# A change to a kernel

A Trainium2 kernel in raw Bass. Each change is traced through the code before it is run; then its result is given, and at the end why.

## The inputs

From the reference program:

~~~python
kernel_name = 'mk_adaln_d1_jaxref_r8_82b8c5'
_drawn_inputs = setup_inputs
def setup_inputs(seed: int=0):
    np.random.seed(seed)
    _w = jnp.asarray
    def _L0_attn_setup():
        import jax, jax.numpy as jnp
        import numpy as np
        NUM_HEADS = 16
        HEAD_DIM = 64
        NEG_INF = -1000000000.0
        def rotary_embedding(x, seq_len, head_dim):
            positions = jnp.arange(seq_len)
            dim_pairs = jnp.arange(0, head_dim, 2)
            freqs = 1.0 / 10000.0 ** (dim_pairs / head_dim)
            angles = positions[:, None] * freqs[None, :]
            cos = jnp.cos(angles)[:, None, :]
            sin = jnp.sin(angles)[:, None, :]
            x1 = x[..., ::2]
            x2 = x[..., 1::2]
            out1 = x1 * cos - x2 * sin
            out2 = x1 * sin + x2 * cos
            return jnp.stack([out1, out2], axis=-1).reshape(x.shape)
        key = jax.random.key(seed)
        k1, k2, k3 = jax.random.split(key, 3)
        batch, seq_len, embed_dim = (2, 256, 128)
        x = jax.random.normal(k1, (batch, seq_len, embed_dim), dtype=jnp.float32)
        W_qkv = jax.random.normal(k2, (embed_dim, 3 * NUM_HEADS * HEAD_DIM), dtype=jnp.float32) * 0.02
        W_out = jax.random.normal(k3, (NUM_HEADS * HEAD_DIM, embed_dim), dtype=jnp.float32) * 0.02
        return {'x': x, 'W_qkv': W_qkv, 'W_out': W_out}
    _L0_attn_in = _L0_attn_setup()
    def _L0_ffn_setup():
        import jax, jax.numpy as jnp
        import numpy as np
        B, S, H, E, K, I = (4, 256, 128, 8, 2, 512)
        GATE_EPS = 1e-06
        LN_EPS = 1e-05
        key = jax.random.key(seed)
        k0, k1, k2, k3 = jax.random.split(key, 4)
        x = jax.random.normal(k0, (B, S, H), jnp.float32)
        gate_w = jax.random.normal(k1, (E, H), jnp.float32) * np.float32(np.sqrt(2.0 / (H + E)))
        expert_bias = jnp.zeros((E,), jnp.float32)
        w_up = jax.random.normal(k2, (E, I, H), jnp.float32) * np.float32(np.sqrt(2.0 / (H + I)))
        w_down = jax.random.normal(k3, (E, H, I), jnp.float32) * np.float32(np.sqrt(2.0 / (H + I)))
        return {'x': x, 'gate_w': gate_w, 'expert_bias': expert_bias, 'w_up': w_up, 'w_down': w_down}
    _L0_ffn_in = _L0_ffn_setup()
    _L0_c = _w((lambda *s: np.random.randn(*s).astype(np.float32) * 0.05)(8, 128))
    _L0_wmod = _w((lambda *s: np.random.randn(*s).astype(np.float32) * 0.05)(128, 6 * 128) * 128 ** (-0.5))
    _d = {'L0_attn_x': _L0_attn_in['x'], 'L0_attn_W_qkv': _L0_attn_in['W_qkv'], 'L0_attn_W_out': _L0_attn_in['W_out'], 'L0_ffn_gate_w': _L0_ffn_in['gate_w'], 'L0_ffn_expert_bias': _L0_ffn_in['expert_bias'], 'L0_ffn_w_up': _L0_ffn_in['w_up'], 'L0_ffn_w_down': _L0_ffn_in['w_down'], 'L0_c': _L0_c, 'L0_wmod': _L0_wmod}
    _x0 = _d['L0_attn_x']
    _d['L0_attn_x'] = jax.random.normal(jax.random.fold_in(jax.random.key(seed), 1), (8, 512, 128), dtype=_x0.dtype)
    del _x0
    return _d
def setup_inputs(seed=0):
    import zlib
    import numpy as np
    out = dict(_drawn_inputs(seed))
    spreads = {'L0_ffn_expert_bias': (0.0, 0.1)}
    factors = {'L0_attn_W_qkv': 5.764, 'L0_attn_W_out': 6.161}
    for name, (base, spread) in spreads.items():
        noise = np.random.default_rng([zlib.crc32(name.encode()), seed]).standard_normal(out[name].shape)
        drawn = base * np.exp(spread * noise) if base else spread * noise
        out[name] = jnp.asarray(drawn.astype(out[name].dtype))
    for name, factor in factors.items():
        out[name] = (out[name] * factor).astype(out[name].dtype)
    return out
~~~

## The kernel

This version passes the check below. Parts that the changes do not touch are left out, as marked.

~~~python
from contextlib import ExitStack
import concourse.bass as bass
from concourse import mybir
F32 = mybir.dt.float32
F32R = mybir.dt.float32r
I32 = mybir.dt.int32
ACT = mybir.ActivationFunctionType
ALU = mybir.AluOpType
AX = mybir.AxisListType
P = 128
B, S, E = 8, 512, 128
NT = B * S // P
# ... lines 13 to 17 left out
NX, I = 8, 512
# ... lines 19 to 21 left out
NQ = NT // 4
GROUPS = ((0, NQ), (NQ, NT))
WH = NX * I // 2
ROW = E + 2 * NX
NTL = 2 * NT * P // S + NX - 1
REGION = B * S + S
SLOTS = NX * REGION + S
CONST = NT + P + 3 * NX + NX * NX + NTL
# ... lines 30 to 44 left out
def adaln_kernel(nc, x_in, w_qkv, w_out, gate_w, expert_bias, w_up, w_down, c_t, w_mod,
                 cos_in, sin_in, ident_in, tri_in, rank_in, const_in, out, xs, ys):
    ctx = ExitStack()
    with ctx:
        def sem(name):
            return ctx.enter_context(nc.semaphore(name))
        def sb(scope, name, shape, dt=F32):
            return scope.enter_context(nc.sbuf_tensor(name, shape, dt))
        ps = ctx.enter_context(nc.psum_tensor("ps", [P, 8, 512], F32))
        x_all = sb(ctx, "x_all", [P, NT, E])
        h_hi = sb(ctx, "h_hi", [P, NT * P], F32R)
        four = sb(ctx, "four", [P, 4, 2 * S])
        rows4 = sb(ctx, "rows4", [B, 4, E])
        ident = sb(ctx, "ident", [P, P])
        stats = sb(ctx, "stats", [P, NT, 6])
        mean = sb(ctx, "mean", [P, NT])
        rstd = sb(ctx, "rstd", [P, NT])
        tmp = sb(ctx, "tmp", [P, 4, NT])
# ... lines 63 to 67 left out
        d_fill, d_xs, s_fill, v_acc = (sem(n) for n in ("d_fill", "d_xs", "s_fill", "v_acc"))
# ... lines 69 to 160 left out
        every = sb(rt, "every", [P, P])
# ... lines 162 to 182 left out
        def columns(first_, count):
            return const[:, first_:first_ + count]
        tok2, upper = columns(0, NT), columns(NT, P)
        base0, steps, expert = (columns(NT + P + NX * i, NX) for i in range(3))
        upto = columns(NT + P + 3 * NX, NX * NX).rearrange("p (a b) -> p a b", a=NX)
        number = columns(NT + P + 3 * NX + NX * NX, NTL)
# ... lines 189 to 235 left out
        def r_norm(e, b, half):
            if half == 0:
                e.wait_ge(r_fac, b + 1)
                if due(b - 1):
                    e.wait_ge(d_xs, 16 * 2 * TB * (b - 1))
# ... lines 241 to 247 left out
        def r_features(e, b):
            e.wait_ge(r_xh, b + 1)
            for t in range(TB):
                mm = e.transpose(ps[:, BANK_R, t * P:(t + 1) * P], rows[b % 2][:, t, 0:E], ident[:])
# ... lines 252 to 259 left out
        def r_back(e, b):
            e.wait_ge(r_ht, b + 1)
            for t in range(TB):
                mm = e.transpose(ps[:, BANK_R, t * P:(t + 1) * P], ht2[:, t * P:(t + 1) * P], ident[:])
# ... lines 264 to 333 left out
        def r_tails(e, b):
# ... lines 335 to 340 left out
            if due(b - 1):
                e.wait_ge(d_xs, 16 * 2 * TB * (b - 1))
# ... lines 343 to 354 left out
        def r_places(e, b):
# ... lines 356 to 359 left out
            e.matmul(ps[:, BANK_R, NX:(TB + 1) * NX], every[:], cum[:].rearrange("p t x -> p (t x)"), start=False,
# ... lines 361 to 373 left out
        def r_slots(e, b):
# ... lines 375 to 380 left out
            if due(b - 1):
                e.wait_ge(d_xs, 16 * 2 * TB * (b - 1))
            e.tensor_copy(slots[b % 2][:].rearrange("p t k -> p k t"), at3[:]).then_inc(r_slot, 1)
        def r_scatter(e, b, first_, last):
# ... lines 385 to 388 left out
            for k in range(first_, last):
                e.indirect_dma_start(xs, bass.IndirectOffsetOnAxis(slots[b % 2][:, k // 2, k % 2:k % 2 + 1], 0),
                                     rows[b % 2][:, k // 2, :], None).then_inc(d_xs, 16)
# ... lines 392 to 465 left out
        def n_stats(e):
            tile_stats(e, NQ, NT)
            group_begin(e, s_dve, first_tick, 1, s_st, s_var)
        def n_factors(e):
            group_end(e, s_dve, first_tick, 1, s_root)
            n = slice(NQ, NT)
            e.scalar_tensor_tensor(out=minus1[:, n], in0=mean[:, n], scalar=-1.0, in1=rstd[:, n],
                                   op0=ALU.mult, op1=ALU.mult).then_inc(n_fac, 1)
        def n_rows(e, i, b, half):
            if half == 0:
                e.wait_ge(n_fac, 1)
                if due(i - 2):
                    e.wait_ge(d_xs, 16 * 2 * TB * (i - 2))
# ... lines 479 to 485 left out
        def n_turn(e, i):
            e.wait_ge(n_xh, i + 1)
            for t in range(TB):
                mm = e.transpose(ps[:, BANK_R, t * P:(t + 1) * P], rows[(i + 1) % 2][:, t, 0:E], ident[:])
# ... lines 490 to 527 left out
        h_lo = sb(att, "h_lo", [P, NT * P], F32R)
# ... lines 529 to 550 left out
        with ExitStack() as ph:
# ... lines 552 to 563 left out
            with nc.Block() as block:
                @block.sync
                def _(e):
# ... lines 567 to 584 left out
                def _(e):
                    e.dma_start(wm[:], w_mod).then_inc(d_m, 16)
                    e.dma_start(ident[:], ident_in).then_inc(d_i, 16)
# ... lines 588 to 607 left out
                def _(e):
# ... lines 609 to 616 left out
                    for b in range(B):
                        mm = e.matmul(ps[:, 4 + b // TB, b % TB * E:(b % TB + 1) * E],
                                      ident[0:B, b:b + 1].to_broadcast([B, P]), rows4[:, 0, :], start=True, stop=True)
                    mm.then_inc(s_gb, 1)
                    for b in range(FIRST):
# ... lines 622 to 625 left out
                        for t in range(TB):
                            mm = e.transpose(ps[:, b % 2, t * P:(t + 1) * P], xh[:, b % 2, t, :], ident[:])
                        mm.then_inc(s_tr, 1)
                @block.vector
                def _(e):
# ... lines 631 to 674 left out
                def _(e):
# ... lines 676 to 678 left out
                    e.memset(every[:], 1.0).then_inc(r_ones, 1)
# ... lines 680 to 685 left out
        with ExitStack() as ph:
# ... lines 687 to 773 left out
            def pe_turn_prob(e, q, u):
# ... lines 775 to 787 left out
                for unit in READ[u]:
                    for kk in range(TILES[unit // 2] + 1):
                        mm = e.transpose(ps[:, PT + at % 2, at_block * P:(at_block + 1) * P],
                                         prob[:, unit, kk * P:(kk + 1) * P], ident[:])
                        at_block += 1
                mm.then_inc(p_t, 1)
            def pe_turn_sum(e, q):
                e.wait_ge(a_rep, q.n + 1)
                e.wait_ge(v_tk, min(q.n + 3, STEPS))
                for i in range(TB):
                    mm = e.transpose(ps[:, W1, i * P:(i + 1) * P],
                                     rrep[:, i, :, :].rearrange("p j f -> p (j f)"), ident[:])
# ... lines 800 to 1033 left out
            def pool_slot(e, i, c):
                q0, _, q2 = pairs(i, c)
# ... lines 1036 to 1070 left out
            with nc.Block() as block:
                @block.sync
                def _(e):
                    all_slots(e, sp_slot)
                @block.tensor
                def _(e):
                    all_slots(e, pe_slot)
                @block.scalar
                def _(e):
# ... lines 1080 to 1084 left out
                def _(e):
# ... lines 1086 to 1089 left out
                def _(e):
# ... lines 1091 to 1099 left out
        with ExitStack() as ph:
# ... lines 1101 to 1105 left out
            y2 = plain[:, 0:NT * 2 * E].rearrange("p (n k f) -> p n k f", k=2, f=E)
            z = plain[:, NT * 2 * E:NT * 2 * E + B * S].rearrange("p (a t f) -> p a t f", a=B, f=E)
            minus = sb(ph, "minus", [P, NT])
            HALVES = 2
            NH2 = NT // HALVES
# ... lines 1111 to 1172 left out
            raw.append(hf[:].rearrange("p a t -> p (a t)"))
            raw.append(yy[:].rearrange("p a t -> p (a t)"))
            def weight(q):
                half = slice(NX // 2 * (q % 2), NX // 2 * (q % 2 + 1))
                return (raw[q].rearrange("p (x i) -> p x i", i=I), wall[:, half, 2 * (q // 2), :],
                        wall[:, half, 2 * (q // 2) + 1, :])
            def high(e, q):
                raw_, hi, lo = weight(q)
                e.wait_ge(d_e[q], 16)
                e.copy(hi, raw_).then_inc(s_whi, 1)
            def low(e, q):
                raw_, hi, lo = weight(q)
                e.wait_ge(s_whi, q + 1)
                e.tensor_tensor(lo, raw_, hi, op=ALU.subtract).then_inc(s_wlo, 1)
            def bank(e, q):
                e.wait_ge(d_e[q], 16)
                if q == 3:
                    e.wait_ge(r_base, B + 1)
                e.copy(ps[:, 4 * q - 8:4 * q - 4, :], raw[q].rearrange("p (a t) -> p a t", t=S)).then_inc(s_bank, 1)
            def low_of_bank(e, q):
                raw_, hi, lo = weight(q)
                e.wait_ge(s_whi, q + 1)
                e.wait_ge(s_bank, q - 1)
                e.tensor_tensor(lo, ps[:, 4 * q - 8:4 * q - 4, :], hi, op=ALU.subtract).then_inc(s_wlo, 1)
            def tile_table(e):
                done, tick = r_t, Count()
                full, heads, ends = (many[:, i, :] for i in range(3))
                which, before, row, col = (tiles[:, i, :] for i in range(4))
                def by_tile(a):
                    return a.unsqueeze(1).to_broadcast([P, NTL, NX])
                def by_expert(a):
                    return a.unsqueeze(2).to_broadcast([P, NTL, NX])
                e.wait_ge(r_base, B + 1)
                e.tensor_tensor(full, base[:], base0, op=ALU.subtract).then_inc(done, 1)
                e.wait_ge(done, tick.after(1))
                e.tensor_tensor(cross[:], full.unsqueeze(2).to_broadcast([P, NX, NX]),
                                steps.unsqueeze(1).to_broadcast([P, NX, NX]), op=ALU.is_gt).then_inc(done, 1)
                e.wait_ge(done, tick.after(1))
                e.tensor_reduce(heads, cross[:], AX.X, ALU.add).then_inc(done, 1)
                e.wait_ge(done, tick.after(1))
                e.tensor_tensor(cross[:], upto, heads.unsqueeze(1).to_broadcast([P, NX, NX]),
                                op=ALU.mult).then_inc(done, 1)
                e.wait_ge(done, tick.after(1))
                e.tensor_reduce(ends, cross[:], AX.X, ALU.add).then_inc(done, 1)
                e.wait_ge(done, tick.after(1))
                e.tensor_tensor(begun[:, 0], by_expert(number), by_tile(ends), op=ALU.is_ge).then_inc(done, 1)
                e.wait_ge(done, tick.after(1))
                e.tensor_tensor(begun[:, 1], begun[:, 0], by_tile(heads), op=ALU.mult).then_inc(done, 1)
                e.tensor_reduce(which, begun[:, 0], AX.X, ALU.add).then_inc(done, 1)
                e.wait_ge(done, tick.after(2))
                e.tensor_reduce(before, begun[:, 1], AX.X, ALU.add).then_inc(done, 1)
                e.tensor_scalar(col, which, NX - 1.0, None, ALU.min).then_inc(done, 1)
                e.wait_ge(done, tick.after(2))
                e.tensor_tensor(row, number, before, op=ALU.subtract).then_inc(done, 1)
                e.tensor_tensor(pick[:], by_expert(col), by_tile(expert), op=ALU.is_equal).then_inc(done, 1)
                e.tensor_scalar(table[:, 0, :], col, 4.0 * I, None, ALU.mult).then_inc(done, 1)
                e.wait_ge(done, tick.after(3))
                e.tensor_scalar(row, row, float(S), None, ALU.mult).then_inc(done, 1)
                e.tensor_scalar(which, which, float(REGION), None, ALU.mult).then_inc(done, 1)
                e.wait_ge(done, tick.after(2))
                e.tensor_tensor(row, row, which, op=ALU.add).then_inc(done, 1)
                e.wait_ge(done, tick.after(1))
                e.tensor_scalar(table[:, 1, :], row, float(NX * REGION), None, ALU.min).then_inc(v_table, 1)
            LATE = [(B, c) for c in range(4, 8)] + [(B + 1, c) for c in range(8)] + [(B + 2, c) for c in range(2)]
            NG = NTL * IC
            LAG = 3
            wt = [sb(ph, f"wt{p}", [P, 4, I], F32R) for p in range(3)]
            xg = sb(ph, "xg", [P, 3, TB, ROW])
            xt_hi = sb(ph, "xt_hi", [P, 2, S], F32R)
            xt_lo = sb(ph, "xt_lo", [P, 2, S], F32R)
            hh = sb(ph, "hh", [P, 4, S], F32R)
            hl = sb(ph, "hl", [P, 4, S], F32R)
            mine = sb(ph, "mine", [P, TB, 2, NX])
            to = sb(ph, "to", [P, 4, TB, 2])
            to_i = sb(ph, "to_i", [P, 4, TB], I32)
            gated = sb(ph, "gated", [P, TB, E])
            (p_x, p_up, p_dn, p_ty, a_xh, a_ge, a_hi, a_y, v_xl, v_hi, v_lo, v_mine, v_to, v_idx, v_y, v_g,
             d_wt0, d_wt1, d_wt2, d_xg0, d_xg1, d_xg2, d_ys0, d_ys1, d_ys2, d_ys3) = (
                sem("d_" + n) for n in (
                    "px", "up", "dn", "ty", "axh", "ge", "ahi", "ay", "vxl", "vhi", "vlo", "vmine", "vto", "vidx", "vy",
# ... lines 1253 to 1258 stand in the diff
                    e.wait_ge(v_xl, j)
                for t in range(TB):
                    mm = e.transpose(ps[:, bank_x, t * P:(t + 1) * P], xg[:, j % 3, t, 0:E], ident[:])
                mm.then_inc(p_x, 1)
            def pe_up(e, g):
                j, c = divmod(g, IC)
                if c == 0:
                    e.wait_ge(d_wt[j % 3], 16 * (j // 3 + 1))
                    e.wait_ge(v_xl, j + 1)
                if due(g - 3):
                    e.wait_ge(a_ge, g - 3)
                o, w = ps[:, g % 4, :], slice(c * P, (c + 1) * P)
                up_hi, up_lo = wt[j % 3][:, 0, w], wt[j % 3][:, 1, w]
                e.matmul(o, up_hi, xt_hi[:, j % 2, :], start=True, stop=False)
                e.matmul(o, up_hi, xt_lo[:, j % 2, :], start=False, stop=False)
                e.matmul(o, up_lo, xt_hi[:, j % 2, :], start=False, stop=True).then_inc(p_up, 1)
            def pe_down(e, g):
                j, c = divmod(g, IC)
                e.wait_ge(v_lo, g + 1)
                if c == 0 and due(j - 1):
                    e.wait_ge(a_y, j - 1)
                o, w = ps[:, bank_y + j % 2, :], slice(c * E, (c + 1) * E)
                dn_hi, dn_lo = wt[j % 3][:, 2, w], wt[j % 3][:, 3, w]
                e.matmul(o, dn_hi, hh[:, g % 4, :], start=(c == 0), stop=False)
                e.matmul(o, dn_hi, hl[:, g % 4, :], start=False, stop=False)
                e.matmul(o, dn_lo, hh[:, g % 4, :], start=False, stop=(c == IC - 1)).then_inc(p_dn, 1)
            def pe_y(e, j):
                e.wait_ge(a_y, j + 1)
                if due(j):
                    e.wait_ge(v_y, j)
                for t in range(TB):
                    mm = e.transpose(ps[:, bank_t, t * P:(t + 1) * P], yt[:, j % 2, t * P:(t + 1) * P], ident[:])
                mm.then_inc(p_ty, 1)
            def act_x(e, j):
                e.wait_ge(p_x, j + 1)
                if due(IC * (j - 1)):
                    e.wait_ge(p_up, IC * (j - 1))
                e.copy(xt_hi[:, j % 2, :], ps[:, bank_x, :]).then_inc(a_xh, 1)
            def act_y(e, j):
                e.wait_ge(p_dn, IC * (j + 1))
                if due(j - 1):
                    e.wait_ge(p_ty, j - 1)
                e.copy(yt[:, j % 2, :], ps[:, bank_y + j % 2, :]).then_inc(a_y, 1)
            def dve_x(e, j):
                e.wait_ge(a_xh, j + 1)
                e.tensor_tensor(xt_lo[:, j % 2, :], ps[:, bank_x, :], xt_hi[:, j % 2, :], op=ALU.subtract).then_inc(v_xl, 1)
            def dve_to(e, j):
                e.wait_ge(d_xg[j % 3], 16 * (j // 3 + 1))
                if due(j):
                    e.wait_ge(v_to, j)
                tail = xg[:, j % 3, :, E:ROW].rearrange("p t (x k) -> p t k x", k=2)
                e.tensor_tensor(mine[:], tail, pick[:, j, :].unsqueeze(1).unsqueeze(1).to_broadcast([P, TB, 2, NX]),
                                op=ALU.mult).then_inc(v_mine, 1)
                e.wait_ge(v_mine, j + 1)
                if due(j - 3):
                    e.wait_ge(d_ys[j % 4], 16 * TB * (j // 4))
                e.tensor_reduce(to[:, j % 4], mine[:], AX.X, ALU.add).then_inc(v_to, 1)
                e.wait_ge(v_to, j + 1)
                e.tensor_copy(to_i[:, j % 4, :], to[:, j % 4, :, 1]).then_inc(v_idx, 1)
            def dve_y(e, j):
                e.wait_ge(p_ty, j + 1)
                if due(j - 1):
                    e.wait_ge(d_ys[(j - 2) % 4], 16 * TB * ((j - 2) // 4 + 1))
                e.tensor_tensor(y4[:, j % 2], ps[:, bank_t, :].rearrange("p (t f) -> p t f", t=TB),
                                to[:, j % 4, :, 0:1].to_broadcast([P, TB, E]), op=ALU.mult).then_inc(v_y, 1)
            def over(b):
                return gb[:, b:b + 1, :].to_broadcast([P, TB, E])
            def dve_residual(e, b):
                n = slice(b * TB, (b + 1) * TB)
                if due(b):
                    e.wait_ge(v_g, 2 * b)
                e.tensor_tensor(gated[:], h_hi[:, b * S:(b + 1) * S].bitcast(F32).rearrange("p (t f) -> p t f", t=TB), over(b),
                                op=ALU.mult).then_inc(v_g, 1)
                e.wait_ge(v_g, 2 * b + 1)
                e.tensor_tensor(x_all[:, n, :], x_all[:, n, :], gated[:], op=ALU.add).then_inc(v_g, 1)
            def copy_weights(e, j, col):
                e.dma_start(wt[j % 3][:].rearrange("p k i -> p (k i)").bitcast(F32),
                            wall[:].rearrange("p x k i -> p (x k i)")[:, bass.ds(col, 4 * I)].bitcast(F32))\
                    .then_inc(d_wt[j % 3], 16)
            def mark_ends(e, first_, last):
                e.wait_ge(v_ended, 1)
                for x in range(first_, last):
                    end = e.value_load(ended[0:1, x:x + 1], min_val=x * REGION, max_val=x * REGION + B * S)
                    e.dma_start(xs[bass.ds(end, S), :].rearrange("(p t) f -> p t f", t=TB),
                                fill[:].unsqueeze(1).to_broadcast([P, TB, ROW])).then_inc(d_fill, 16)
            with nc.Block() as block:
                @block.sync
                def _(e):
                    sp_raw(e, 2)
                    sp_raw(e, 3)
                    for i, c in LATE:
                        route_sp(e, i, c)
                    mark_ends(e, 0, NX // 2)
                    e.wait_ge(v_table, 1)
                    for j in range(NTL):
                        col = e.value_load(table[0:1, 0, j:j + 1], min_val=0, max_val=(NX - 1) * 4 * I)
                        row = e.value_load(table[0:1, 1, j:j + 1], min_val=0, max_val=NX * REGION)
                        if j == 0:
                            e.wait_ge(s_wlo, 4)
                            copy_weights(e, j, col)
                            e.wait_ge(d_xs, 16 * 2 * NT)
                            e.wait_ge(d_fill, 16 * (NX + 1))
                        if due(j - 2):
                            e.wait_ge(p_x, j - 2)
                            e.wait_ge(v_idx, j - 2)
                        e.dma_start(xg[:, j % 3].rearrange("p t f -> p (t f)"),
                                    xs[bass.ds(row, S), :].rearrange("(p t) f -> p (t f)", t=TB)).then_inc(d_xg[j % 3], 16)
                        if due(j - 2):
                            e.wait_ge(p_dn, IC * (j - 2))
                        if j:
                            copy_weights(e, j, col)
                    load_results(e)
                    ov = out.rearrange("(n p) f -> p n f", p=P)
                    for b in range(B):
                        n = slice(b * TB, (b + 1) * TB)
                        e.wait_ge(v_out[b // PER], b % PER + 1)
                        e.dma_start(ov[:, n, :], x_all[:, n, :]).then_inc(d_out, 16)
                    e.wait_ge(d_out, 16 * B)
                @block.tensor
                def _(e):
                    for b in range(B):
                        mm = e.matmul(ps[:, b // TB, b % TB * E:(b % TB + 1) * E],
                                      ident[0:B, b:b + 1].to_broadcast([B, P]), rows4[:, 3, :], start=True, stop=True)
                    mm.then_inc(s_gb, 1)
# ... lines 1383 to 1390 stand in the diff
                            pe_up(e, g)
                            if g % IC == 0 and g // IC + 1 < NTL:
                                pe_x(e, g // IC + 1)
                        if 0 <= g - LAG < NG:
                            pe_down(e, g - LAG)
                        q = g - LAG - 2
                        if q >= 0 and q % IC == IC - 1:
                            pe_y(e, q // IC)
                @block.scalar
                def _(e):
                    high(e, 0)
                    high(e, 1)
                    e.wait_ge(s_gb, 1)
                    e.copy(gb[:].rearrange("p b f -> p (b f)"),
                           ps[:, 0:2, :].rearrange("p b f -> p (b f)")).then_inc(s_gbc, 1)
                    for i, c in LATE:
                        route_act_part(e, i, c, 0)
                        route_act_part(e, i, c, 1)
                        route_act(e, i, c)
                        if (i, c) == (B + 1, 0):
                            high(e, 2)
                    bank(e, 2)
                    high(e, 3)
                    bank(e, 3)
                    mark_ends(e, NX // 2, NX)
                    act_x(e, 0)
                    for g in range(NG + LAG + 2):
                        if g < NG:
                            e.wait_ge(p_up, g + 1)
                            if due(g - 3):
                                e.wait_ge(v_lo, g - 3)
                            e.activation(hf[:, g % 4, :], ps[:, g % 4, :], ACT.Gelu).then_inc(a_ge, 1)
                            if g % 2:
                                e.wait_ge(a_ge, g + 1)
                                if due(g - 3):
                                    e.wait_ge(p_dn, g - 3)
                                e.copy(hh[:, g % 4, :], hf[:, g % 4, :]).then_inc(a_hi, 1)
                            if g % IC == 1 and g // IC + 1 < NTL:
                                act_x(e, g // IC + 1)
                        q = g - LAG - 1
                        if q >= 0 and q % IC == IC - 1:
                            act_y(e, q // IC)
                    for g in range(HALVES):
                        end_norm(e, g)
                @block.vector
                def _(e):
                    for i, c in LATE:
                        if (i, c) == (B + 1, 0):
                            e.wait_ge(r_fac, B)
                            low(e, 0)
                            low(e, 1)
                        route_dve(e, i, c)
                        route_cum(e, i, c)
                        route_dve_last(e, i, c)
                    e.wait_ge(r_base, B + 1)
                    e.tensor_copy(ended[:], base[:]).then_inc(v_ended, 1)
                    low_of_bank(e, 2)
                    tile_table(e)
                    low_of_bank(e, 3)
                    e.wait_ge(s_gbc, 1)
                    e.wait_ge(d_h2, 16 * B)
                    dve_x(e, 0)
                    dve_to(e, 0)
                    for g in range(NG + LAG + 3):
                        if g < NG:
                            if due(g - 3):
                                e.wait_ge(p_dn, g - 3)
                            if g % 2:
                                e.wait_ge(a_hi, g // 2 + 1)
                            else:
                                e.wait_ge(a_ge, g + 1)
                                e.tensor_copy(hh[:, g % 4, :], hf[:, g % 4, :]).then_inc(v_hi, 1)
                                e.wait_ge(v_hi, g // 2 + 1)
                            e.tensor_tensor(hl[:, g % 4, :], hf[:, g % 4, :], hh[:, g % 4, :],
                                            op=ALU.subtract).then_inc(v_lo, 1)
                            if g % IC == 1 and g // IC + 1 < NTL:
                                dve_x(e, g // IC + 1)
                            if g % IC == 2 and g // IC + 1 < NTL:
                                dve_to(e, g // IC + 1)
                            if g % IC == 3 and g // IC < B:
# ... lines 1471 to 1490 left out
                def _(e):
# ... lines 1492 to 1502 left out
def kernel(L0_attn_x, L0_attn_W_qkv, L0_attn_W_out, L0_ffn_gate_w, L0_ffn_expert_bias, L0_ffn_w_up, L0_ffn_w_down,
# ... lines 1504 to 1517 left out
    arrays = {
# ... lines 1519 to 1530 left out
        "ident": np.eye(P, dtype=np.float32),
# ... lines 1532 to 1535 left out
    consts = [2.0 * (k[:, None] + P * np.arange(NT)[None, :]), np.triu(np.ones((P, P)), 1)]
# ... lines 1537 to 1548 left out
~~~

## The check

Each version is built for the chip and then run in the instruction-level simulator with its race detector on. The run must end, and the outputs must be finite and agree with the reference within bounds. A version can fail by a data race, a semaphore race, a deadlock, NaN or inf, wrong values, a read of memory that it has not written, or a refusal by the build. The simulator fills memory that was never written with NaN and refuses most reads of bytes that still belong to an earlier tile.

## Change 1, to the kernel above

~~~diff
--- before.py
+++ after.py
@@ -1253,6 +1253,9 @@
                     "vg", "wt0", "wt1", "wt2", "xg0", "xg1", "xg2", "ys0", "ys1", "ys2", "ys3"))
             d_wt, d_xg, d_ys = (d_wt0, d_wt1, d_wt2), (d_xg0, d_xg1, d_xg2), (d_ys0, d_ys1, d_ys2, d_ys3)
             bank_y, bank_t, bank_x = 4, 6, 7
+            def keep_busy(e, bank_, count):
+                for _ in range(count):
+                    e.matmul(ps[:, bank_, 0:P], ident[:], every[:], start=True, stop=True)
             def pe_x(e, j):
                 e.wait_ge(d_xg[j % 3], 16 * (j // 3 + 1))
                 if due(j):
@@ -1383,8 +1386,14 @@
                     for i, c in LATE:
                         spare_read(e, i, c - 1)
                         route_pe(e, i, c)
+                        if (i, c) == (B, 6):
+                            keep_busy(e, 4, 13)
+                        if (i, c) == (B + 1, 2):
+                            keep_busy(e, 5, 8)
                     e.wait_ge(s_gbc, 1)
                     e.wait_ge(s_wlo, 4)
+                    e.wait_ge(d_xs, 16 * 2 * NT)
+                    keep_busy(e, 0, 7)
                     pe_x(e, 0)
                     for g in range(NG + LAG + 3):
                         if g < NG:
~~~

### Trace

1. The diff, hunk by hunk.
- Hunk 1 adds `keep_busy`: `count` matmuls of `ident[:]` by `every[:]` into `ps[:, bank_, 0:P]`, with no wait and no increment.
- Hunk 2 adds calls on TensorE: 13 into bank 4 after slot `(B, 6)`, 8 into bank 5 after `(B + 1, 2)`, then `e.wait_ge(d_xs, 16 * 2 * NT)` and 7 into bank 0 ahead of `pe_x(e, 0)`.

2. Operands. `ident` is F32 [128, 128], loaded by `e.dma_start(ident[:], ident_in)`. `every` is [128, 128] with the default F32, set by `e.memset(every[:], 1.0)`. Both are written in the first printed phase, and TensorE already reads both in `r_back` and `r_places`. The output is 128 fp32 columns, 512 bytes, inside one bank. The operands are legal and written.

3. The new wait. NT = 8 × 512 / 128 = 32, so the target is 1024. `r_scatter` adds 16 per scatter; the waits `16 * 2 * TB * (b - 1)` imply 2 × TB = 8 scatters per batch, so 8 × 8 × 16 = 1024. This is the full count, the value SyncE waits for at j = 0, so no partial set of completions meets it. Can a scatter depend on TensorE work after the wait? All `route_pe` calls come before it, and `pe_x(e, 0)` already needs `d_xg[0]`, whose DMA SyncE issues behind the same `d_xs` wait. No cycle is added.

4. Bank 0, its earlier users. The `gb` matmuls fill banks 0 and 1; ScalarE copies `ps[:, 0:2, :]` and raises `s_gbc`, which TensorE waits for. `bank(e, 2)` writes `4 * 2 - 8 : 4 * 2 - 4`, banks 0 to 3, and `low_of_bank(e, 2)` reads them. `s_wlo` counts `low` 0, `low` 1, `low_of_bank` 2, `low_of_bank` 3, all on VectorE, so 4 is the total. Does a filler overwrite raw weights still to be read? `e.wait_ge(s_wlo, 4)` stands above the call, and `low_of_bank` itself waits on `s_bank`, so both accesses are finished.

5. Bank 0, its next user. `pe_up(e, 0)` writes `ps[:, 0, :]` with `start=True` over all 512 columns. The Trainium skill, page "PSUM — Partial Sum Buffer", states that matmuls start and complete in program order and that a first matmul clears the bank's bits and overwrites. The ones left by the fillers vanish. The Gelu read waits on `p_up`, raised by a later matmul, hence after the fillers.

6. Banks 4 and 5 against `bank(e, 3)`. ScalarE writes `4 * 3 - 8 : 4 * 3 - 4`, banks 4 to 7. Nothing signals the fillers directly. Is that write ordered behind them? For q = 3 the line `e.wait_ge(r_base, B + 1)` precedes it, and ScalarE has run every `route_act` of `LATE` first. `LATE` continues after `(9, 2)` with `(9, 3)` to `(9, 7)`, `(10, 0)`, `(10, 1)`. An increment on a routing matmul issued in one of those slots covers both filler runs by in-order completion. `r_places` forms the places with a matmul of `every` and `cum`, and `bank(e, 3)` also overwrites banks 6 and 7, so the `r_base` wait fits the role of marking the end of routing's PSUM use. The slot in which the last routing matmul is issued, and the increment of `r_base`, are left out. The printed lines show no break, but the order for bank 5 is not fully shown.

7. Banks 4 and 5 against routing. Is `BANK_R` 4 or 5? Its value, `spare_read` and the `route_*` bodies are left out. Were it either, a filler would overwrite columns 0 to 127 while another engine reads them. No printed access in this block names bank 4 or 5 during `LATE`; `bank(e, 2)` takes banks 0 to 3 without the `r_base` wait, which places routing somewhere in 4 to 7.

8. Later use of 4 and 5. The fillers change only written-bits and bytes that ScalarE replaces; `low_of_bank(e, 3)` reads plain data behind `s_bank >= 2`. `pe_down` opens bank 4 at g = 0 and bank 5 at g = 4 with `start=(c == 0)`, and for the last tile, j = 22, bank 4 again; each group starts clean. No semaphore count moves.

9. Weighing. Bank 0 closes on `s_wlo >= 4` and `s_gbc >= 1`; the new wait is a full count without a cycle; values are untouched. No fault follows from the printed lines. The riskiest access is the run of 8 into bank 5 against ScalarE's copy in `bank(e, 3)`, closed by `e.wait_ge(r_base, B + 1)` provided a routing matmul follows slot `(9, 2)`. A PSUM race there or on `BANK_R` is possible only. The forecast is a pass.

Verdict before the run: it passes the check (chance of passing: 62 in 100).

### Result

The version passed the check. It also gave the right result on a Trainium2 chip.

## Why change 1 passed

A near version failed with a semaphore race:

~~~text
SemaphoreRace: PE (I-15551) waits for semaphore $110 d_xs >= 944, which can be met by Pool (I-18325) (incremented it to 784), Pool (I-18328) (incremented it to 800), Pool (I-18331) (incremented it to 816), Pool (I-18334) (incremented it to 832), Pool (I-18337) (incremented it to 848), Pool (I-18340) (incremented it to 864), Pool (I-18343) (incremented it to 880), Pool (I-18346) (incremented it to 896), Pool (I-18352) (incremented it to 912), Pool (I-18355) (incremented it to 928), Pool (I-18358) (incremented it to 944) and also by Pool (I-18340) (incremented it to 864), Pool (I-18343) (incremented it to 880), Pool (I-18346) (incremented it to 896), Pool (I-18352) (incremented it to 912), Poo [cut]
~~~

From that version to this one:

~~~diff
--- before.py
+++ after.py
@@ -1393,6 +1393,6 @@
                     e.wait_ge(s_gbc, 1)
                     e.wait_ge(s_wlo, 4)
-                    e.wait_ge(d_xs, 16 * (2 * NT - 5))
-                    keep_busy(e, 0, 22)
+                    e.wait_ge(d_xs, 16 * 2 * NT)
+                    keep_busy(e, 0, 7)
                     pe_x(e, 0)
                     for g in range(NG + LAG + 3):
~~~

The most fragile new line is TensorE's wait on `d_xs`. Each scatter in `r_scatter` adds 16. With NT = 32, `16 * 2 * NT` is 1024, all 64 scatters, the value SyncE also waits for.

The near version waited for `16 * (2 * NT - 5)` = 16 × 59 = 944, five scatters short. The message shows PE (I-15551) at `d_xs >= 944`, met by Pool increments ending at I-18358 and also by a set starting at I-18340. The printed waits `16 * 2 * TB * (b - 1)` sit at batch ends, multiples of 128; the last batch end below 1024 is 896. So 944 falls among the last batch's eight scatters.

The deciding rule is in the Trainium skill, page "DMA: Bandwidth & Descriptors": with several DMAs in flight on one semaphore, later completions can fill an intermediate count. The message agrees. At 1024 only the full set meets the wait.

That wait guards no data: `keep_busy` reads `ident` and `every`, and `pe_x` has its own `d_xg` wait. Harm on a chip is therefore unlikely (not run). The message does not name the filler count, 22 against 7. Bank 0 is closed by `s_wlo >= 4` and `s_gbc >= 1`.

The trace in hindsight. Step 3 decided it: 8 × 8 × 16 = 1024 is the full count, which the near version's 944 was not. Step 3 inferred eight scatters per batch from the waits, since the calls of `r_scatter` are left out. Steps 6 and 7 rested on left-out lines: the increment of `r_base`, the value of `BANK_R`, the `route_*` bodies. The pass with the race detector settles both doubts for the simulator: no race against `bank(e, 3)` or routing was reported on banks 4 and 5. The chip run gave the right result as well.

To carry over. When a change adds a wait on a semaphore that several DMAs in flight increment, compute the target and check that it equals the full count of all DMAs on that semaphore that can have been issued by that point, finished ones included, except those whose increments are ordered after the counted ones. This applies even where the wait only paces filler work.
